# A change to a kernel

A Trainium2 kernel in raw Bass. Each change is traced through the code before it is run; then its result is given, and at the end why.

## The inputs

From the reference program:

~~~python
kernel_name = 'mk_hybrid_d1_jaxref_r8_ad1b65'
~~~

The reference program's inputs, by name, type and shape:

~~~text
L0_attn_a_x: float32 [4, 1024, 128]
L0_attn_a_w_qkv: float32 [384, 128]
L0_attn_a_b_qkv: float32 [384]
L0_attn_a_w_o: float32 [128, 128]
L0_attn_a_b_o: float32 [128]
L0_attn_b_Wq: float32 [128, 128]
L0_attn_b_bq: float32 [128]
L0_attn_b_Wk: float32 [128, 128]
L0_attn_b_bk: float32 [128]
L0_attn_b_Wv: float32 [128, 128]
L0_attn_b_bv: float32 [128]
L0_attn_b_Wo: float32 [128, 128]
L0_attn_b_bo: float32 [128]
L0_ffn_Wg: float32 [8, 128]
L0_ffn_W1: float32 [8, 352, 128]
L0_ffn_W2: float32 [8, 352, 128]
L0_ffn_W3: float32 [8, 128, 352]
~~~

## The kernel

This version passes the check below. Parts that the changes do not touch are left out, as marked.

~~~python
from contextlib import ExitStack
import concourse.bass as bass
from concourse import mybir
F32 = mybir.dt.float32
F32R = mybir.dt.float32r
U32 = mybir.dt.uint32
ALU = mybir.AluOpType
ACT = mybir.ActivationFunctionType
AX_X = mybir.AxisListType.X
P = 128
B, N, D = 4, 1024, 128
TPB = N // P
TILES = B * TPB
E, HID, TOP = 8, 352, 2
NA = 8
NB, DB = 16, 8
EPS = 1e-5
CT = 4
CHUNK = CT * P
CHUNKS = TILES // CT
PAD = CT
BLOCKS = [(0, 128), (128, 128), (256, 96)]
NBLK = len(BLOCKS)
KPC = E * NBLK
GH = 4
GPB = NB // GH
GROUPS = B * GPB
SR = P // GH
GC = GH * DB
class Chip:
    def __init__(self, nc, ctx):
        self.nc, self.ctx = nc, ctx
    def sb(self, name, shape, dt=F32):
        return self.ctx.enter_context(self.nc.sbuf_tensor(name, shape, dt))
    def sem(self, name):
        return self.ctx.enter_context(self.nc.semaphore(name))
def residual_tiles(x, first, count):
    return x[:, bass.ds(first + PAD, count), :]
def attention_a(nc, c, io):
    with ExitStack() as ctx:
        def sb(name, shape, dt=F32):
            return ctx.enter_context(nc.sbuf_tensor(name, shape, dt))
        def psum(name, shape):
            return ctx.enter_context(nc.psum_tensor(name, shape, F32))
# ... lines 45 to 59 left out
        stats = sb("a_stats", [P, TPB, 6])
# ... lines 61 to 66 left out
        x_in = c.sem("a_x_in")
# ... lines 68 to 89 left out
        block = ctx.enter_context(nc.Block())
        @block.sync
        def _(sp):
            for b in range(B):
                sp.dma_start(c.x[:, PAD + b * TPB:PAD + (b + 1) * TPB, :],
                             io["x"][b].rearrange("(p j) d -> p j d", p=P)).then_inc(x_in, 16)
        @block.scalar
        def _(act):
            for dst, src in loads:
                act.dma_start(dst[:], src).then_inc(w_in, 16)
            act.wait_ge(dve_step, TILES * 2 + 1)
            nc.scalar.activation(c.rstd[:, PAD:PAD + TILES], c.rstd[:, PAD:PAD + TILES], ACT.Sqrt).then_inc(sqrt_done, 1)
            with act.Fori(0, B) as b:
                act.wait_ge(xt_ready, b + 1)
                nc.scalar.activation(xnt[:], p_t[:], ACT.Copy).then_inc(xnt_ready, 1)
                act.wait_ge(vkwo_ready, b + 1)
                nc.scalar.activation(vk_wo[:], p_fold[:, 0:D], ACT.Copy).then_inc(vkwo_copied, 1)
                act.wait_ge(fold_ready, b + 1)
                nc.scalar.activation(fold[:], p_fold[:, D:2 * D], ACT.Copy).then_inc(fold_copied, 1)
        @block.vector
        def _(dve):
            nc.vector.memset(ones[:], 1.0)
            nc.vector.memset(c.mv[:], 0.0)
            nc.vector.memset(c.rstd[:], 1.0)
            nc.vector.memset(c.x[:, 0:PAD, :], 0.0)
            nc.vector.memset(c.x[:, PAD + TILES:, :], 0.0)
            for t in range(TILES):
                if t == 0:
                    dve.wait_ge(x_in, 16 * B)
                if t >= TPB:
                    dve.wait_ge(dve_step, 2 * (t - TPB) + 1)
                nc.vector.bn_stats(stats[:, t % TPB, :], c.x[:, PAD + t, :]).then_inc(dve_step, 1)
                dve.wait_ge(dve_step, 2 * t + 1)
                nc.vector.bn_aggr(c.mv[:, PAD + t, :], stats[:, t % TPB, :]).then_inc(dve_step, 1)
            dve.wait_ge(dve_step, 2 * TILES)
            nc.vector.tensor_scalar(c.rstd[:, PAD:PAD + TILES], c.mv[:, PAD:PAD + TILES, 1], EPS, None, ALU.add).then_inc(dve_step, 1)
            dve.wait_ge(sqrt_done, 1)
            nc.vector.reciprocal(c.rstd[:, PAD:PAD + TILES], c.rstd[:, PAD:PAD + TILES]).then_inc(rstd_ready, 1)
            dve.wait_ge(rstd_ready, 1)
            dve.wait_ge(w_in, 16 * len(loads))
            step = 2 * TILES + 1
            with dve.Fori(0, B) as b:
                with_first = b * (2 * TPB) + step
                for t in range(TPB):
                    last = nc.vector.tensor_scalar(xn[:, t, :], residual_tiles(c.x, b * TPB + t, 1)[:, 0, :],
                                                   c.mv[:, bass.ds(b * TPB + (PAD + t), 1), 0],
                                                   c.rstd[:, bass.ds(b * TPB + (PAD + t), 1)],
                                                   ALU.subtract, ALU.mult)
                last.then_inc(xn_ready, 1)
                for t in range(TPB):
                    dve.wait_ge(kv_ready, b * TPB + (t + 1))
                    if t >= 2:
                        dve.wait_ge(vk_ready, b * TPB + (t - 1))
                    nc.vector.tensor_tensor(kv[:, t % 2, :], p_kv[t % 2][:, 0:2 * D], bkv[:],
                                            ALU.add).then_inc(kv_copied, 1)
                dve.wait_ge(vk_ready, (b + 1) * TPB)
                nc.vector.tensor_tensor(vk[:], p_acc[:, 0:P], mask[:], ALU.mult).then_inc(vk_masked, 1)
                dve.wait_ge(fold_ready, b + 1)
                dve.wait_ge(fold_copied, b + 1)
                nc.vector.tensor_tensor(bias_row[:], p_fold[0:1, 2 * D:3 * D], bo[:], ALU.add).then_inc(bias_copied, 1)
                dve.wait_ge(y_ready, b + 1)
                nc.vector.tensor_tensor(residual_tiles(c.x, b * TPB, TPB), residual_tiles(c.x, b * TPB, TPB),
                                        p_y[:], ALU.add).then_inc(y_added, 1)
                nc.vector.drain()
                for t in range(TPB):
                    nc.vector.bn_stats(stats[:, t, :], residual_tiles(c.x, b * TPB + t, 1)[:, 0, :]).then_inc(dve_step, 1)
                nc.vector.drain()
                for t in range(TPB):
                    nc.vector.bn_aggr(moments[:, t, :], stats[:, t, :]).then_inc(dve_step, 1)
                nc.vector.drain()
                nc.vector.tensor_copy(c.mv[:, bass.ds(b * TPB + PAD, TPB), :], moments[:]).then_inc(moved, 1)
                dve.wait_ge(moved, b + 1)
        @block.tensor
        def _(pe):
            pe.wait_ge(w_in, 16 * len(loads))
            with pe.Fori(0, B) as b:
                pe.wait_ge(xn_ready, b + 1)
                for t in range(TPB):
                    last = nc.tensor.transpose(p_t[:, t * P:(t + 1) * P], xn[:, t, :], c.ident[:])
                last.then_inc(xt_ready, 1)
                pe.wait_ge(xnt_ready, b + 1)
                for t in range(TPB):
                    if t >= 2:
                        pe.wait_ge(kv_copied, b * TPB + (t - 1))
                    nc.tensor.matmul(p_kv[t % 2][:, 0:2 * D], xnt[:, t * P:(t + 1) * P], wkv[:],
                                     start=True, stop=True).then_inc(kv_ready, 1)
                    if t >= 1:
                        pe.wait_ge(kv_copied, b * TPB + t)
                        nc.tensor.matmul(p_acc[:, 0:P], kv[:, (t - 1) % 2, D:2 * D], kv[:, (t - 1) % 2, 0:D],
                                         start=t == 1, stop=False).then_inc(vk_ready, 1)
                pe.wait_ge(kv_copied, (b + 1) * TPB)
                nc.tensor.matmul(p_acc[:, 0:P], kv[:, (TPB - 1) % 2, D:2 * D], kv[:, (TPB - 1) % 2, 0:D],
                                 start=False, stop=True).then_inc(vk_ready, 1)
                pe.wait_ge(vk_masked, b + 1)
                nc.tensor.matmul(p_fold[:, 0:D], vk[:], wo[:], start=True, stop=True).then_inc(vkwo_ready, 1)
                pe.wait_ge(vkwo_copied, b + 1)
                nc.tensor.matmul(p_fold[:, D:2 * D], wq[:], vk_wo[:], start=True, stop=True)
                nc.tensor.matmul(p_fold[0:1, 2 * D:3 * D], bq[:], vk_wo[:], start=True, stop=True).then_inc(fold_ready, 1)
                pe.wait_ge(fold_copied, b + 1)
                pe.wait_ge(bias_copied, b + 1)
                for t in range(TPB):
                    nc.tensor.matmul(p_y[:, t, :], xnt[:, t * P:(t + 1) * P], fold[:], start=True, stop=False)
                    last = nc.tensor.matmul(p_y[:, t, :], ones[:], bias_row[:], start=False, stop=True)
                last.then_inc(y_ready, 1)
                pe.wait_ge(y_added, b + 1)
def feed_forward(nc, c, io, tag, out=None):
    WC = 2 * HID + NBLK * D
    UNROLL = 2
    MID = list(range(KPC))
    with ExitStack() as ctx:
        def sb(name, shape, dt=F32):
            return ctx.enter_context(nc.sbuf_tensor(f"{tag}_{name}", shape, dt))
        def psum(name, shape):
            return ctx.enter_context(nc.psum_tensor(f"{tag}_{name}", shape, F32))
        def sem(name):
            return c.sem(f"{tag}_{name}")
# ... lines 206 to 228 left out
        stats = sb("stats", [P, CT, 6])
# ... lines 230 to 265 left out
        stored = sem("stored")
        def three(out_ap, lhs, rhs, start=True, stop=True):
            nc.tensor.matmul(out_ap, lhs[0], rhs[0], start=start, stop=False)
            nc.tensor.matmul(out_ap, lhs[1], rhs[0], start=False, stop=False)
            return nc.tensor.matmul(out_ap, lhs[0], rhs[1], start=False, stop=stop)
        block = ctx.enter_context(nc.Block())
        @block.sync
        def _(sp):
            sp.dma_start(wg_raw[:], io["wg"]).then_inc(wg_in, 16)
            for e in range(E):
                if e >= 2:
                    sp.wait_ge(weights_ready, e)
                sp.dma_start(w_raw[:, e % 2, :], io["w_ffn"][e]).then_inc(raw_in[e % 2], 16)
            if out is not None:
                halves = TPB // CT
                rows = out.rearrange("b (p j) d -> p b j d", p=P)
                with sp.Fori(0, B) as b:
                    for h in range(halves):
                        sp.wait_ge(x_added, b * halves + (h + 2))
                        sp.dma_start(rows[:, bass.ds(b, 1), h * CT:(h + 1) * CT, :][:, 0],
                                     residual_tiles(c.x, b * TPB + h * CT, CT)).then_inc(stored, 16)
                sp.wait_ge(stored, 16 * CHUNKS)
        @block.gpsimd
        def _(pool):
            def scale(mixed, u, e, count):
                pool.wait_ge(mix_ready, mixed)
                pool.wait_ge(xwt_ready, count) if count is not None else None
                nc.gpsimd.tensor_tensor(xw[:], xn[u][:], mix[u][:, :, e:e + 1].broadcast_to([P, CT, D]),
                                        ALU.mult).then_inc(xw_ready, 1)
            scale(1, 0, 0, None)
            with pool.Fori(0, CHUNKS // UNROLL) as i:
                for u in range(UNROLL):
                    for e in range(1, E + 1):
                        done = i * (UNROLL * E) + (u * E + e)
                        if e < E:
                            scale(i * UNROLL + (u + 1), u, e, done)
                        else:
                            scale(i * UNROLL + (u + 2), 1 - u, 0, done)
        @block.scalar
        def _(act):
            act.wait_ge(var_ready, 1)
            nc.scalar.activation(c.rstd[:, PAD:PAD + TILES], c.rstd[:, PAD:PAD + TILES], ACT.Sqrt).then_inc(sqrt_ready, 1)
            act.wait_ge(wg_in, 16)
            nc.scalar.activation(wg_hi[:], wg_raw[:], ACT.Copy).then_inc(split_hi, 1)
            for e in range(E):
                act.wait_ge(raw_in[e % 2], 16 * (e // 2 + 1))
                nc.scalar.activation(w_hi[:, e, :], w_raw[:, e % 2, :], ACT.Copy).then_inc(split_hi, 1)
            def hi_of_xt(u, count):
                act.wait_ge(xt_ready, count)
                nc.scalar.activation(xt_hi[u][:], p_t[:], ACT.Copy).then_inc(xt_hi_ready, 1)
            def hi_of_xw(v, count):
                act.wait_ge(xwt_ready, count)
                nc.scalar.activation(xw_hi[v][:], p_xw[:], ACT.Copy).then_inc(xw_hi_ready, 1)
            def hi_of_hid(k, hid_count, down_count, rows):
                act.wait_ge(hid_ready, hid_count)
                act.wait_ge(down_done, down_count)
                nc.scalar.activation(hid_hi[k % 3][0:rows, :], hid[k % 3][0:rows, :], ACT.Copy).then_inc(hid_hi_ready, 1)
            hi_of_xt(0, 1)
            hi_of_xw(0, 1)
            with act.Fori(0, CHUNKS // UNROLL) as i:
                for u in range(UNROLL):
                    for k in range(KPC):
                        kk = i * (UNROLL * KPC) + (u * KPC + k)
                        e, j = k // NBLK, k % NBLK
                        rows = BLOCKS[j][1]
                        if k == 2:
                            act.wait_ge(down_done, i * (UNROLL * KPC) + (u * KPC + 4))
                            nc.scalar.activation(y_t[:], p_y[:], ACT.Copy).then_inc(y_copied, 1)
                        act.wait_ge(gate_ready, kk + 1)
                        nc.scalar.activation(gate[k % 2][0:rows, :], p_gate[k % 2][0:rows, :], ACT.Silu).then_inc(silu_done, 1)
                        hi_of_hid(k - 1, kk + 2, kk + 1, BLOCKS[(k - 1) % NBLK][1])
                        if k == 11:
                            hi_of_xt(1 - u, i * UNROLL + (u + 2))
                        if j == 1:
                            hi_of_xw((e + 1) % 2, i * (UNROLL * E) + (u * E + e + 2))
            hi_of_hid(KPC - 1, CHUNKS * KPC + 2, CHUNKS * KPC + 1, BLOCKS[-1][1])
            act.wait_ge(down_done, CHUNKS * KPC + 4)
            nc.scalar.activation(y_t[:], p_y[:], ACT.Copy).then_inc(y_copied, 1)
        STEPS = 4 * CT + 3
        @block.vector
        def _(dve):
            def step(ins):
                ins.then_inc(dve_step, 1)
            def norm(first, u):
                for t in range(CT):
# ... lines 351 to 385 left out
            PRE = 2 * CT + 3
            OWN = {13: CT, 14: 2 * CT, 17: 3 * CT}
            nc.vector.tensor_scalar(c.rstd[:, PAD:PAD + TILES], c.mv[:, PAD:PAD + TILES, 1], EPS, None, ALU.add).then_inc(var_ready, 1)
            for v in range(1, 3):
                nc.vector.memset(hid[v][:], 0.0).then_inc(hid_ready, 1)
# ... lines 391 to 395 left out
            dve.wait_ge(sqrt_ready, 1)
            nc.vector.reciprocal(c.rstd[:, PAD:PAD + TILES], c.rstd[:, PAD:PAD + TILES]).then_inc(var_ready, 1)
            dve.wait_ge(var_ready, 2)
            norm(0, 0)
# ... lines 400 to 413 left out
            with dve.Fori(0, CHUNKS // UNROLL) as i:
                for u in range(UNROLL):
                    s = i * (UNROLL * STEPS) + (u * STEPS + PRE)
                    for k in range(KPC):
# ... lines 418 to 447 left out
                        if k == 14:
                            nc.vector.tensor_copy(c.mv[:, bass.ds(i * (UNROLL * CT) + u * CT, CT), :], moments[:]).then_inc(moved, 1)
                        if k == 15:
                            copy_scores(i * UNROLL + (u + 2))
# ... lines 452 to 471 left out
        def _(pe):
            def transposes(dst, src, ready):
                for t in range(CT):
                    last = nc.tensor.transpose(dst[:, t * P:(t + 1) * P], src(t), c.ident[:])
                last.then_inc(ready, 1)
            def scores(u, count):
                pe.wait_ge(xt_lo_ready, count)
                for t in range(CT):
                    at = slice(t * P, (t + 1) * P)
                    last = three(p_score[:, t, :], (xt_hi[u][:, at], xt_lo[u][:, at]), (wg_hi[:], wg_lo[:]))
                last.then_inc(scores_ready, 1)
# ... lines 483 to 536 left out
def project_qkv(nc, c, io, tag):
    with ExitStack() as ctx:
        def sb(name, shape, dt=F32):
            return ctx.enter_context(nc.sbuf_tensor(f"{tag}_{name}", shape, dt))
        def psum(name, shape):
            return ctx.enter_context(nc.psum_tensor(f"{tag}_{name}", shape, F32))
        def sem(name):
            return c.sem(f"{tag}_{name}")
# ... lines 545 to 558 left out
        block = ctx.enter_context(nc.Block())
        @block.sync
        def _(sp):
            sp.dma_start(w[:], io["w_b"]).then_inc(w_in, 16)
            sp.dma_start(bias[:], io["b_b"]).then_inc(w_in, 16)
        @block.scalar
        def _(act):
            act.wait_ge(var_ready, 1)
            nc.scalar.activation(c.rstd[:, PAD:PAD + TILES], c.rstd[:, PAD:PAD + TILES], ACT.Sqrt).then_inc(sqrt_done, 1)
            with act.Fori(0, B // 2) as i:
                for u in range(2):
                    act.wait_ge(xt_ready, i * 2 + (u + 1))
                    nc.scalar.activation(xnt[u][:], p_t[:], ACT.Copy).then_inc(xnt_ready, 1)
        @block.vector
        def _(dve):
            nc.vector.tensor_scalar(c.rstd[:, PAD:PAD + TILES], c.mv[:, PAD:PAD + TILES, 1], EPS, None, ALU.add).then_inc(var_ready, 1)
            dve.wait_ge(sqrt_done, 1)
            nc.vector.reciprocal(c.rstd[:, PAD:PAD + TILES], c.rstd[:, PAD:PAD + TILES]).then_inc(var_ready, 1)
            dve.wait_ge(var_ready, 2)
            dve.wait_ge(w_in, 32)
            with dve.Fori(0, B // 2) as i:
                for u in range(2):
                    b = i * 2 + u
                    for t in range(TPB):
                        at = bass.ds(b * TPB + (PAD + t), 1)
                        last = nc.vector.tensor_scalar(xn[u][:, t, :], c.x[:, at, :][:, 0, :], c.mv[:, at, 0], c.rstd[:, at],
                                                       ALU.subtract, ALU.mult)
                    last.then_inc(xn_ready, 1)
                    for t in range(TPB):
                        dve.wait_ge(qkv_ready, b * TPB + (t + 1))
                        nc.vector.tensor_tensor(c.qkv[:, :, bass.ds(b * GPB + 1, GPB), t, :],
                                                p_qkv[t % 4][:, 0:3 * D].rearrange("p (a g d) -> p a g d", a=3, g=GPB),
                                                bias[:].rearrange("p (a g d) -> p a g d", a=3, g=GPB),
                                                ALU.add).then_inc(qkv_stored, 1)
        @block.tensor
        def _(pe):
            pe.wait_ge(w_in, 32)
            with pe.Fori(0, B // 2) as i:
                for u in range(2):
                    b = i * 2 + u
                    pe.wait_ge(xn_ready, b + 1)
                    for t in range(TPB):
                        last = nc.tensor.transpose(p_t[:, t * P:(t + 1) * P], xn[u][:, t, :], c.ident[:])
                    last.then_inc(xt_ready, 1)
                    pe.wait_ge(xnt_ready, b + 1)
                    for t in range(TPB):
                        if t >= 4:
                            pe.wait_ge(qkv_stored, b * TPB + (t - 3))
                        nc.tensor.matmul(p_qkv[t % 4][:, 0:3 * D], xnt[u][:, t * P:(t + 1) * P], w[:],
                                         start=True, stop=True).then_inc(qkv_ready, 1)
                    pe.wait_ge(qkv_stored, b * TPB + TPB)
def softmax_attention(nc, c, io, tag):
    SCALE = float(DB) ** -0.5
    HALF = N // 2
    QUADS = 2 * TPB
    S_TILES = TPB * GH
    LEAD = 4
    O_AT, Q_AT, K_AT, M_AT = 2, 5, 7, QUADS - 1
    with ExitStack() as ctx:
        def sb(name, shape, dt=F32):
            return ctx.enter_context(nc.sbuf_tensor(f"{tag}_{name}", shape, dt))
        def psum(name, shape):
            return ctx.enter_context(nc.psum_tensor(f"{tag}_{name}", shape, F32))
        def sem(name):
            return c.sem(f"{tag}_{name}")
        q_nat = [sb(f"q_nat{u}", [P, TPB, GH, SR]) for u in range(2)]
        k_nat = sb("k_nat", [P, TPB, GH, SR])
        q_t = sb("q_t", [P, N], F32R)
        k_t = [sb(f"k_t{u}", [P, N], F32R) for u in range(2)]
        qm_t = [sb(f"qm_t{u}", [P, N], F32R) for u in range(2)]
        q_pad = [sb(f"q_pad{u}", [P, GH, N], F32R) for u in range(2)]
        k_pad = [sb(f"k_pad{u}", [P, GH, N], F32R) for u in range(2)]
        v_nat = [sb(f"v_nat{u}", [P, TPB, GH, 32]) for u in range(2)]
        row_max = [sb(f"row_max{u}", [P, TPB, GH]) for u in range(2)]
        prob = [sb(f"prob{n}", [P, HALF]) for n in range(2 * GH)]
        o_t = sb("o_t", [P, N])
        o_den = sb("o_den", [P, TPB, GH])
        p_s = [psum(f"p_s{u}", [P, N]) for u in range(2)]
        p_e = [psum(f"p_e{u}", [P, HALF]) for u in range(2)]
        p_o = psum("p_o", [P, N])
        hi_ready = sem("hi_ready")
        stack_ready = sem("stack_ready")
        v_ready = sem("v_ready")
# ... lines 642 to 649 left out
        s_ready = sem("s_ready")
# ... lines 651 to 656 left out
        exp_done = sem("exp_done")
        pv_done = sem("pv_done")
        o_copied = sem("o_copied")
# ... lines 660 to 677 left out
        FIRST = [("q", 0, 0), ("k", 0, 0)] + [("s", 0, n) for n in range(LEAD)]
        ALL = FIRST + [x for g in range(GROUPS + 1) for x in users(g)] + [("o", GROUPS - 1, 0)]
        PLACE = {x: n for n, x in enumerate(ALL) if x is not None}
        FREED = {"s": (max_done, S_TILES, 0), "q": (qt_copied, 1, 0), "k": (kt_copied, 1, 0),
                 "m": (qm_copied, 1, 0), "o": (o_done, 1, 1)}
        def count(group, shift, per, k):
            return group * per + (shift * per + k + 1)
        block = ctx.enter_context(nc.Block())
        def steps(eng, body):
            body(0, 0)
            with eng.Fori(0, (GROUPS - 2) // 2) as i:
                for u in range(2):
                    body(i * 2 + (1 + u), 3 + u)
            body(GROUPS - 1, GROUPS - 1)
            body(GROUPS, GROUPS)
        @block.sync
        def _(sp):
            def pads(dst, src, done):
                for h in range(GH):
                    rows = slice(SR * h, SR * (h + 1))
                    sp.dma_start(dst[rows, h, :].bitcast(F32), src[rows, :].bitcast(F32)).then_inc(done, 16)
            def step(g, r):
                if r < GROUPS:
                    sp.wait_ge(v_ready, count(g, 0, 1, 0))
                    sp.wait_ge(kt_copied, count(g, 0, 1, 0))
                    pads(k_pad[r % 2], k_t[r % 2], k_pad_in)
                if r + 1 < GROUPS:
                    sp.wait_ge(qt_copied, count(g, 1, 1, 0))
                    pads(q_pad[(r + 1) % 2], q_t, q_pad_in)
            sp.wait_ge(zeroed, 4)
            sp.wait_ge(q_pad_zeroed, 1)
            sp.wait_ge(qt_copied, 1)
            pads(q_pad[0], q_t, q_pad_in)
            steps(sp, step)
        @block.gpsimd
        def _(pool):
            def stack(g, r):
                u = r % 2
                q = c.qkv[:, 0, bass.ds(g + 1, 1), :, :][:, 0].rearrange("p t (h d) -> p t h d", h=GH)
                k = c.qkv[:, 1, bass.ds(g + 1, 1), :, :][:, 0].rearrange("p t (h d) -> p t h d", h=GH)
                pool.wait_ge(hi_ready, count(g, 0, 2, 0))
                nc.gpsimd.tensor_tensor(q_nat[u][:, :, :, DB:2 * DB], q, q_nat[u][:, :, :, 0:DB], ALU.subtract)
                nc.gpsimd.tensor_copy(q_nat[u][:, :, :, 2 * DB:3 * DB], q_nat[u][:, :, :, 0:DB])
                nc.gpsimd.memset(q_nat[u][:, :, :, 3 * DB:3 * DB + 2], 0.0).then_inc(stack_ready, 1)
                pool.wait_ge(hi_ready, count(g, 0, 2, 1))
                nc.gpsimd.tensor_tensor(k_nat[:, :, :, 2 * DB:3 * DB], k, k_nat[:, :, :, 0:DB], ALU.subtract)
                nc.gpsimd.tensor_copy(k_nat[:, :, :, DB:2 * DB], k_nat[:, :, :, 0:DB]).then_inc(stack_ready, 1)
            def values(g, r):
                v = c.qkv[:, 2, bass.ds(g + 1, 1), :, :][:, 0].rearrange("p t (h d) -> p t h d", h=GH)
                nc.gpsimd.tensor_copy(v_nat[r % 2][:, :, :, 0:DB], v).then_inc(v_ready, 1)
            def step(g, r):
                if r + 1 < GROUPS:
                    stack(g + 1, r + 1)
                elif r < GROUPS:
                    pool.wait_ge(pv_done, count(g, -2, QUADS, QUADS - 1))
                if r < GROUPS:
                    values(g, r)
            for u in range(2):
                nc.gpsimd.memset(q_nat[u][:, :, :, 3 * DB:], 0.0)
                nc.gpsimd.memset(v_nat[u][:, :, :, DB:], 0.0).then_inc(zeroed, 1)
            nc.gpsimd.memset(k_nat[:, :, :, 3 * DB:], 0.0).then_inc(zeroed, 1)
            pool.wait_ge(zeroed, 3)
            for u in range(2):
                nc.gpsimd.memset(v_nat[u][:, :, :, DB:DB + 1], 1.0)
            nc.gpsimd.memset(k_nat[:, :, :, 3 * DB:3 * DB + 2], 1.0)
            for u in range(2):
                last = nc.gpsimd.memset(k_pad[u][:].bitcast(F32), 0.0)
            last.then_inc(zeroed, 1)
            stack(0, 0)
            steps(pool, step)
        @block.scalar
        def _(act):
            def his(g, r):
                for n, dst in enumerate((q_nat[r % 2], k_nat)):
                    src = c.qkv[:, n, bass.ds(g + 1, 1), :, :][:, 0].rearrange("p t (h d) -> p t h d", h=GH)
                    nc.scalar.activation(dst[:, :, :, 0:DB].bitcast(F32R), src, ACT.Copy).then_inc(hi_ready, 1)
            def place(x):
                return p_s[PLACE[x] % 2]
            def q_copy(g, r):
                act.wait_ge(qt_ready, count(g, 0, 1, 0))
                if r > 0:
                    act.wait_ge(q_pad_in, count(g, -1, 64, 63))
                nc.scalar.activation(q_t[:], place(("q", r, 0))[:], ACT.Copy).then_inc(qt_copied, 1)
            def k_copy(g, r):
                act.wait_ge(kt_ready, count(g, 0, 1, 0))
                nc.scalar.activation(k_t[r % 2][:], place(("k", r, 0))[:], ACT.Copy).then_inc(kt_copied, 1)
            def step(g, r):
                for q in range(QUADS):
                    for h in range(GH):
                        if r > 0:
                            e = 4 * q + h
                            act.wait_ge(st_ready, count(g, -1, 4 * QUADS, e))
                            nc.scalar.activation(prob[(q % 2) * GH + h][:], p_e[e % 2][:], ACT.Exp,
                                                 scale=SCALE).then_inc(exp_done, 1)
                        if h == 0 and r + 1 < GROUPS:
                            if q == 1:
                                if r == 0:
                                    act.wait_ge(kt_ready, 1)
                                his(g + 1, r + 1)
                            if q == Q_AT + 1:
                                q_copy(g + 1, r + 1)
                            if q == K_AT + 1:
                                k_copy(g + 1, r + 1)
                if r < GROUPS:
                    act.wait_ge(qm_ready, count(g, 0, 1, 0))
                    nc.scalar.activation(qm_t[r % 2][:], place(("m", r, 0))[:], ACT.Copy).then_inc(qm_copied, 1)
                if r > 0:
                    act.wait_ge(pv_done, count(g, -1, QUADS, QUADS - 1))
                    nc.scalar.activation(o_t[:], p_o[:], ACT.Copy).then_inc(o_copied, 1)
            act.wait_ge(zeroed, 3)
            his(0, 0)
            q_copy(0, 0)
            k_copy(0, 0)
            steps(act, step)
        @block.vector
        def _(dve):
            def tile_max(group, shift, r, n):
                dve.wait_ge(s_ready, count(group, shift, S_TILES, n))
                nc.vector.reduce_max(row_max[(r + shift) % 2][:, n // GH, n % GH:n % GH + 1],
                                     p_s[PLACE[("s", r + shift, n)] % 2][:], AX_X).then_inc(max_done, 1)
            def normalize(g, r):
                src = p_s[PLACE[("o", r, 0)] % 2][:].rearrange("p (t h s) -> p t h s", t=TPB, h=GH)
                dve.wait_ge(ot_ready, count(g, 1, 1, 0))
                nc.vector.reciprocal(o_den[:], src[:, :, :, DB]).then_inc(den_done, 1)
                dve.wait_ge(den_done, count(g, 1, 1, 0))
                nc.vector.tensor_tensor(c.qkv[:, 0, bass.ds(g + 1, 1), :, :][:, 0].rearrange("p t (h d) -> p t h d", h=GH),
                                        src[:, :, :, 0:DB], o_den[:].unsqueeze(3).broadcast_to([P, TPB, GH, DB]),
                                        ALU.mult).then_inc(o_done, 1)
            def step(g, r):
                u = r % 2
                for q in range(QUADS):
                    for n in (2 * q, 2 * q + 1):
                        if n + LEAD < S_TILES:
                            if r < GROUPS:
                                tile_max(g, 0, r, n + LEAD)
                        elif r + 1 < GROUPS:
                            tile_max(g, 1, r, n + LEAD - S_TILES)
                        if n + LEAD == S_TILES - 1 and r < GROUPS:
                            dve.wait_ge(max_done, count(g, 0, S_TILES, S_TILES - 1))
                            nc.vector.tensor_scalar(q_nat[u][:, :, :, 3 * DB].bitcast(F32R), row_max[u][:], -1.0, None,
                                                    ALU.mult).then_inc(neg_hi, 1)
                            dve.wait_ge(neg_hi, count(g, 0, 1, 0))
                            nc.vector.scalar_tensor_tensor(
                                out=q_nat[u][:, :, :, 3 * DB + 1].bitcast(F32R), in0=row_max[u][:], scalar=-1.0,
                                in1=q_nat[u][:, :, :, 3 * DB], op0=ALU.mult, op1=ALU.subtract).then_inc(m_ready, 1)
                    if q == O_AT and r > 0:
                        normalize(g - 2, r - 2)
            for u in range(2):
                last = nc.vector.memset(q_pad[u][:].bitcast(F32), 0.0)
            last.then_inc(q_pad_zeroed, 1)
            nc.vector.memset(o_t[:], 1.0).then_inc(o_copied, 1)
            for n in range(LEAD):
                tile_max(0, 0, 0, n)
            steps(dve, step)
            normalize(GROUPS - 1, GROUPS - 1)
        @block.tensor
        def _(pe):
            def place(group, shift, x):
                n = PLACE[x]
                before = [m for m in range(n % 2, n, 2) if ALL[m] is not None]
                if before:
                    kind, at, k = ALL[before[-1]]
                    freed, per, late = FREED[kind]
                    if (kind, at) != ("o", -1) or True:
                        pe.wait_ge(freed, count(group, at - (x[1] - shift) + late, per, k))
                return p_s[n % 2]
            def transposes(dst, src, ready):
                for t in range(TPB):
                    last = nc.tensor.transpose(dst[:, t * P:(t + 1) * P], src(t), c.ident[:])
                last.then_inc(ready, 1)
            def scores(g, r, shift, n):
                u, t, h = (r + shift) % 2, n // GH, n % GH
                if n == 0:
                    pe.wait_ge(q_pad_in, count(g, shift, 64, 63))
                    pe.wait_ge(kt_copied, count(g, shift, 1, 0))
                dst = place(g, shift, ("s", r + shift, n))
                for half in range(2):
                    last = nc.tensor.matmul(dst[:, half * HALF:(half + 1) * HALF], q_pad[u][:, h, t * P:(t + 1) * P],
                                            k_t[u][:, half * HALF:(half + 1) * HALF], start=True, stop=True)
                last.then_inc(s_ready, 1)
            def scores_t(g, r, q, h):
                u, e, blk, half = (r - 1) % 2, 4 * q + h, q // 2, q % 2
                if e == 0:
                    pe.wait_ge(qm_copied, count(g, -1, 1, 0))
                    pe.wait_ge(k_pad_in, count(g, -1, 64, 63))
                if r > 1 or e >= 2:
                    if e >= 2:
                        pe.wait_ge(exp_done, count(g, -1, 4 * QUADS, e - 2))
                nc.tensor.matmul(p_e[e % 2][:], k_pad[u][:, h, blk * P:(blk + 1) * P],
                                 qm_t[u][:, half * HALF:(half + 1) * HALF], start=True, stop=True).then_inc(st_ready, 1)
            def output(g, r, q):
                u, blk, half = (r - 1) % 2, q // 2, q % 2
                if q == 0:
                    pe.wait_ge(v_ready, count(g, -1, 1, 0))
                    pe.wait_ge(o_copied, count(g, -1, 1, 0))
                pe.wait_ge(exp_done, count(g, -1, 4 * QUADS, 4 * q + 3))
                for h in range(GH):
                    last = nc.tensor.matmul(p_o[32 * h:32 * (h + 1), half * HALF:(half + 1) * HALF],
                                            v_nat[u][:, blk, h, :], prob[(q % 2) * GH + h][:],
                                            start=blk == 0, stop=blk == TPB - 1)
                last.then_inc(pv_done, 1)
            def stack_t(g, r, shift, kind, src, stacked, ready):
                pe.wait_ge(stack_ready, count(g, shift, 2, stacked))
                transposes(place(g, shift, (kind, r + shift, 0)), src, ready)
            def step(g, r):
                for q in range(QUADS):
                    for n in range(2):
                        if r > 0:
                            scores_t(g, r, q, 2 * n)
                            scores_t(g, r, q, 2 * n + 1)
                        tile = 2 * q + n + LEAD
                        if tile < S_TILES:
                            if r < GROUPS:
                                scores(g, r, 0, tile)
                        elif r + 1 < GROUPS:
                            scores(g, r, 1, tile - S_TILES)
                    if q == O_AT and r > 0:
                        pe.wait_ge(o_copied, count(g, -1, 1, 0))
                        transposes(place(g, -2, ("o", r - 2, 0)), lambda t: o_t[:, t * P:(t + 1) * P], ot_ready)
                    if q == Q_AT and r + 1 < GROUPS:
                        stack_t(g, r, 1, "q", lambda t: q_nat[(r + 1) % 2][:, t], 0, qt_ready)
                    if q == K_AT and r + 1 < GROUPS:
                        stack_t(g, r, 1, "k", lambda t: k_nat[:, t], 1, kt_ready)
                    if q == M_AT and r < GROUPS:
                        pe.wait_ge(m_ready, count(g, 0, 1, 0))
                        transposes(place(g, 0, ("m", r, 0)), lambda t: q_nat[r % 2][:, t], qm_ready)
                    if r > 0 and q >= 1:
                        output(g, r, q - 1)
                if r > 0:
                    output(g, r, QUADS - 1)
            stack_t(0, 0, 0, "q", lambda t: q_nat[0][:, t], 0, qt_ready)
            stack_t(0, 0, 0, "k", lambda t: k_nat[:, t], 1, kt_ready)
            for n in range(LEAD):
                scores(0, 0, 0, n)
            steps(pe, step)
            pe.wait_ge(o_copied, GROUPS + 1)
            transposes(place(GROUPS - 1, 0, ("o", GROUPS - 1, 0)), lambda t: o_t[:, t * P:(t + 1) * P], ot_ready)
def project_out(nc, c, io, tag):
    with ExitStack() as ctx:
        def sb(name, shape, dt=F32):
            return ctx.enter_context(nc.sbuf_tensor(f"{tag}_{name}", shape, dt))
        def psum(name, shape):
            return ctx.enter_context(nc.psum_tensor(f"{tag}_{name}", shape, F32))
        def sem(name):
            return c.sem(f"{tag}_{name}")
        w = sb("w", [P, D])
        bias = sb("bias", [1, D])
        ones = sb("ones", [1, P])
        o = [sb(f"o{u}", [P, TPB, D]) for u in range(2)]
        o_t = [sb(f"o_t{u}", [P, N]) for u in range(2)]
        stats = sb("stats", [P, TPB, 6])
        moments = sb("moments", [P, TPB, 2])
        p_t = [psum(f"p_t{u}", [P, N]) for u in range(2)]
# ... lines 931 to 940 left out
        block = ctx.enter_context(nc.Block())
        @block.sync
        def _(sp):
            sp.dma_start(w[:], io["wo_b"]).then_inc(w_in, 16)
            sp.dma_start(bias[:], io["bo_b"]).then_inc(w_in, 16)
        @block.scalar
        def _(act):
            with act.Fori(0, B // 2) as i:
                for u in range(2):
                    b = i * 2 + u
                    nc.scalar.activation(o[u][:].rearrange("p t (g d) -> p g t d", g=GPB),
                                         c.qkv[:, 0, bass.ds(b * GPB + 1, GPB), :, :], ACT.Copy).then_inc(gathered, 1)
                for u in range(2):
                    act.wait_ge(t_ready, i * 2 + (u + 1))
                    nc.scalar.activation(o_t[u][:], p_t[u][:], ACT.Copy).then_inc(t_copied, 1)
        @block.vector
        def _(dve):
            nc.vector.memset(ones[:], 1.0).then_inc(ones_ready, 1)
            with dve.Fori(0, B // 2) as i:
                for u in range(2):
                    b = i * 2 + u
                    dve.wait_ge(y_ready, b + 1)
                    nc.vector.tensor_tensor(residual_tiles(c.x, b * TPB, TPB), residual_tiles(c.x, b * TPB, TPB),
                                            p_y[u][:], ALU.add).then_inc(x_added, 1)
                    nc.vector.drain()
                    for t in range(TPB):
                        nc.vector.bn_stats(stats[:, t, :], residual_tiles(c.x, b * TPB + t, 1)[:, 0, :]).then_inc(counted, 1)
                    nc.vector.drain()
                    for t in range(TPB):
                        nc.vector.bn_aggr(moments[:, t, :], stats[:, t, :]).then_inc(counted, 1)
                    nc.vector.drain()
                    nc.vector.tensor_copy(c.mv[:, bass.ds(b * TPB + PAD, TPB), :], moments[:]).then_inc(moved, 1)
                    dve.wait_ge(moved, b + 1)
        @block.tensor
        def _(pe):
            pe.wait_ge(w_in, 32)
            pe.wait_ge(ones_ready, 1)
            with pe.Fori(0, B // 2) as i:
                for u in range(2):
                    pe.wait_ge(gathered, i * 2 + (u + 1))
                    for t in range(TPB):
                        last = nc.tensor.transpose(p_t[u][:, t * P:(t + 1) * P], o[u][:, t, :], c.ident[:])
                    last.then_inc(t_ready, 1)
                for u in range(2):
                    pe.wait_ge(t_copied, i * 2 + (u + 1))
                    for t in range(TPB):
                        nc.tensor.matmul(p_y[u][:, t, :], o_t[u][:, t * P:(t + 1) * P], w[:], start=True, stop=False)
                        last = nc.tensor.matmul(p_y[u][:, t, :], ones[:], bias[:], start=False, stop=True)
                    last.then_inc(y_ready, 1)
                for u in range(2):
                    pe.wait_ge(x_added, i * 2 + (u + 1))
def load_only(nc, c, io):
    with ExitStack() as ctx:
        stats = ctx.enter_context(nc.sbuf_tensor("l_stats", [P, TILES, 6], F32))
        x_in = c.sem("l_x_in"); st = c.sem("l_st")
        block = ctx.enter_context(nc.Block())
        @block.sync
        def _(sp):
            for b in range(B):
                sp.dma_start(c.x[:, PAD + b * TPB:PAD + (b + 1) * TPB, :],
                             io["x"][b].rearrange("(p j) d -> p j d", p=P)).then_inc(x_in, 16)
            sp.dma_start(c.ident[:], io["ident"]).then_inc(x_in, 16)
            sp.dma_start(c.iota[:], io["iota"]).then_inc(x_in, 16)
        @block.vector
        def _(dve):
            nc.vector.memset(c.x[:, 0:PAD, :], 0.0)
            nc.vector.memset(c.x[:, PAD + TILES:, :], 0.0)
            nc.vector.memset(c.mv[:], 0.0)
            nc.vector.memset(c.rstd[:], 1.0).then_inc(st, 1)
            dve.wait_ge(st, 1)
            dve.wait_ge(x_in, 16 * B + 32)
            for t in range(TILES):
                nc.vector.bn_stats(stats[:, t, :], c.x[:, PAD + t, :]).then_inc(st, 1)
            dve.wait_ge(st, TILES + 1)
            for t in range(TILES):
                nc.vector.bn_aggr(c.mv[:, PAD + t, :], stats[:, t, :]).then_inc(st, 1)
def store(nc, c, out):
    with ExitStack() as ctx:
        stored = c.sem("stored")
        block = ctx.enter_context(nc.Block())
        @block.sync
        def _(sp):
            for b in range(B):
                sp.dma_start(out[b].rearrange("(p j) d -> p j d", p=P),
                             c.x[:, PAD + b * TPB:PAD + (b + 1) * TPB, :]).then_inc(stored, 16)
            sp.wait_ge(stored, 16 * B)
def program(nc, io, out, phases="AFBF"):
    with ExitStack() as ctx:
        c = Chip(nc, ctx)
        c.x = c.sb("x", [P, TILES + 2 * PAD, D])
        c.mv = c.sb("mean_var", [P, TILES + 2 * PAD, 2])
        c.rstd = c.sb("rstd", [P, TILES + 2 * PAD])
        c.ident = c.sb("ident", [P, P])
        c.iota = c.sb("iota", [P, E])
        for n, ph in enumerate(phases):
            if ph == "A":
                attention_a(nc, c, io)
            if ph == "L":
                load_only(nc, c, io)
            if ph == "B":
                with nc.sbuf_tensor("qkv", [P, 3, GROUPS + 1, TPB, GC], F32) as qkv:
                    c.qkv = qkv
                    project_qkv(nc, c, io, "q")
                    softmax_attention(nc, c, io, "s")
                    project_out(nc, c, io, "o")
            if ph == "F":
                feed_forward(nc, c, io, f"f{n}", out if n == len(phases) - 1 else None)
        if phases[-1] != "F":
            store(nc, c, out)
def layouts(a):
    import numpy as np
    g = {k: np.asarray(v) for k, v in a.items()}
    w_qkv, b_qkv = g["L0_attn_a_w_qkv"], g["L0_attn_a_b_qkv"]
    wo_a = g["L0_attn_a_w_o"].T.reshape(NA, D // NA, D).transpose(1, 0, 2).reshape(D, D)
    w_ffn = np.zeros((E, D, 2 * HID + NBLK * D), np.float32)
    w_ffn[:, :, 0:HID] = g["L0_ffn_W1"].transpose(0, 2, 1)
    w_ffn[:, :, HID:2 * HID] = g["L0_ffn_W2"].transpose(0, 2, 1)
    for j, (first, rows) in enumerate(BLOCKS):
        w_ffn[:, 0:rows, 2 * HID + j * D:2 * HID + (j + 1) * D] = g["L0_ffn_W3"][:, :, first:first + rows].transpose(0, 2, 1)
    io = {
        "x": g["L0_attn_a_x"],
        "wkv_a": w_qkv[D:].T, "wq_a": w_qkv[:D], "wo_a": wo_a,
        "bkv_a": np.broadcast_to(b_qkv[D:], (P, 2 * D)), "bq_a": b_qkv[:D, None],
        "bo_a": g["L0_attn_a_b_o"][None, :],
        "head_mask": (np.arange(P)[:, None] % NA == np.arange(P)[None, :] % NA).astype(np.float32),
        "ident": np.eye(P, dtype=np.float32),
        "w_b": np.concatenate([g[f"L0_attn_b_W{n}"] for n in "qkv"], 1),
        "b_b": np.broadcast_to(np.concatenate([g[f"L0_attn_b_b{n}"] for n in "qkv"]), (P, 3 * D)),
        "wo_b": g["L0_attn_b_Wo"], "bo_b": g["L0_attn_b_bo"][None, :],
        "wg": g["L0_ffn_Wg"].T,
        "w_ffn": w_ffn,
        "iota": np.broadcast_to(np.arange(E, dtype=np.float32), (P, E)),
    }
    return {k: np.ascontiguousarray(v) for k, v in io.items()}
def kernel(**inputs):
# ... lines 1076 to 1079 left out
    io = {k: nc.dram_tensor(f"in_{k}", v.shape, F32, kind="ExternalInput").ap() for k, v in arrays.items()}
    out = nc.dram_tensor("out", (B, N, D), F32, kind="ExternalOutput").ap()
# ... lines 1082 to 1085 left out
~~~

## The check

Each version is built for the chip and then run in the instruction-level simulator with its race detector on. The run must end, and the outputs must be finite and agree with the reference within bounds. A version can fail by a data race, a semaphore race, a deadlock, NaN or inf, wrong values, a read of memory that it has not written, or a refusal by the build. The simulator fills memory that was never written with NaN and refuses most reads of bytes that still belong to an earlier tile.

## Change 1, to the kernel above

~~~diff
--- before.py
+++ after.py
@@ -613,6 +613,9 @@
     QUADS = 2 * TPB
     S_TILES = TPB * GH
     LEAD = 4
+    TURNS = [("scores_t", 0, 0), ("scores", 0, 0), ("scores", 0, 1), ("scores_t", 1, 0), ("output", 0, 0),
+             ("scores_t", 2, 0), ("scores", 1, 0), ("scores", 1, 1), ("scores_t", 3, 0), ("output", 0, 1)]
+    PARTS = sum(kind == "output" for kind, _, _ in TURNS)
     O_AT, Q_AT, K_AT, M_AT = 2, 5, 7, QUADS - 1
     with ExitStack() as ctx:
         def sb(name, shape, dt=F32):
@@ -785,6 +788,7 @@
                     act.wait_ge(pv_done, count(g, -1, QUADS, QUADS - 1))
                     nc.scalar.activation(o_t[:], p_o[:], ACT.Copy).then_inc(o_copied, 1)
             act.wait_ge(zeroed, 3)
+            nc.scalar.activation(prob[0][:, 0:GH], c.ident[:, 0:GH], ACT.Exp)
             his(0, 0)
             q_copy(0, 0)
             k_copy(0, 0)
@@ -845,16 +849,17 @@
                 for t in range(TPB):
                     last = nc.tensor.transpose(dst[:, t * P:(t + 1) * P], src(t), c.ident[:])
                 last.then_inc(ready, 1)
-            def scores(g, r, shift, n):
+            def scores(g, r, shift, n, half):
                 u, t, h = (r + shift) % 2, n // GH, n % GH
-                if n == 0:
+                x = ("s", r + shift, n)
+                if n == 0 and half == 0:
                     pe.wait_ge(q_pad_in, count(g, shift, 64, 63))
                     pe.wait_ge(kt_copied, count(g, shift, 1, 0))
-                dst = place(g, shift, ("s", r + shift, n))
-                for half in range(2):
-                    last = nc.tensor.matmul(dst[:, half * HALF:(half + 1) * HALF], q_pad[u][:, h, t * P:(t + 1) * P],
-                                            k_t[u][:, half * HALF:(half + 1) * HALF], start=True, stop=True)
-                last.then_inc(s_ready, 1)
+                dst = place(g, shift, x) if half == 0 else p_s[PLACE[x] % 2]
+                ins = nc.tensor.matmul(dst[:, half * HALF:(half + 1) * HALF], q_pad[u][:, h, t * P:(t + 1) * P],
+                                       k_t[u][:, half * HALF:(half + 1) * HALF], start=True, stop=True)
+                if half == 1:
+                    ins.then_inc(s_ready, 1)
             def scores_t(g, r, q, h):
                 u, e, blk, half = (r - 1) % 2, 4 * q + h, q // 2, q % 2
                 if e == 0:
@@ -865,32 +870,38 @@
                         pe.wait_ge(exp_done, count(g, -1, 4 * QUADS, e - 2))
                 nc.tensor.matmul(p_e[e % 2][:], k_pad[u][:, h, blk * P:(blk + 1) * P],
                                  qm_t[u][:, half * HALF:(half + 1) * HALF], start=True, stop=True).then_inc(st_ready, 1)
-            def output(g, r, q):
+            def output(g, r, q, part):
                 u, blk, half = (r - 1) % 2, q // 2, q % 2
-                if q == 0:
-                    pe.wait_ge(v_ready, count(g, -1, 1, 0))
-                    pe.wait_ge(o_copied, count(g, -1, 1, 0))
-                pe.wait_ge(exp_done, count(g, -1, 4 * QUADS, 4 * q + 3))
+                if part == 0:
+                    if q == 0:
+                        pe.wait_ge(v_ready, count(g, -1, 1, 0))
+                        pe.wait_ge(o_copied, count(g, -1, 1, 0))
+                    pe.wait_ge(exp_done, count(g, -1, 4 * QUADS, 4 * q + 3))
+                cols = HALF // PARTS
                 for h in range(GH):
-                    last = nc.tensor.matmul(p_o[32 * h:32 * (h + 1), half * HALF:(half + 1) * HALF],
-                                            v_nat[u][:, blk, h, :], prob[(q % 2) * GH + h][:],
-                                            start=blk == 0, stop=blk == TPB - 1)
-                last.then_inc(pv_done, 1)
+                    last = nc.tensor.matmul(p_o[32 * h:32 * (h + 1), half * HALF + part * cols:half * HALF + (part + 1) * cols],
+                                            v_nat[u][:, blk, h, :], prob[(q % 2) * GH + h][:, part * cols:(part + 1) * cols],
+                                            start=blk == 0 and part == 0, stop=blk == TPB - 1,
+                                            skip_group_check=PARTS > 1)
+                if part == PARTS - 1:
+                    last.then_inc(pv_done, 1)
             def stack_t(g, r, shift, kind, src, stacked, ready):
                 pe.wait_ge(stack_ready, count(g, shift, 2, stacked))
                 transposes(place(g, shift, (kind, r + shift, 0)), src, ready)
             def step(g, r):
                 for q in range(QUADS):
-                    for n in range(2):
-                        if r > 0:
-                            scores_t(g, r, q, 2 * n)
-                            scores_t(g, r, q, 2 * n + 1)
-                        tile = 2 * q + n + LEAD
-                        if tile < S_TILES:
-                            if r < GROUPS:
-                                scores(g, r, 0, tile)
-                        elif r + 1 < GROUPS:
-                            scores(g, r, 1, tile - S_TILES)
+                    for kind, n, half in TURNS:
+                        if kind == "scores_t" and r > 0:
+                            scores_t(g, r, q, n)
+                        if kind == "scores":
+                            tile = 2 * q + n + LEAD
+                            if tile < S_TILES:
+                                if r < GROUPS:
+                                    scores(g, r, 0, tile, half)
+                            elif r + 1 < GROUPS:
+                                scores(g, r, 1, tile - S_TILES, half)
+                        if kind == "output" and r > 0 and q >= 1:
+                            output(g, r, q - 1, half)
                     if q == O_AT and r > 0:
                         pe.wait_ge(o_copied, count(g, -1, 1, 0))
                         transposes(place(g, -2, ("o", r - 2, 0)), lambda t: o_t[:, t * P:(t + 1) * P], ot_ready)
@@ -901,14 +912,14 @@
                     if q == M_AT and r < GROUPS:
                         pe.wait_ge(m_ready, count(g, 0, 1, 0))
                         transposes(place(g, 0, ("m", r, 0)), lambda t: q_nat[r % 2][:, t], qm_ready)
-                    if r > 0 and q >= 1:
-                        output(g, r, q - 1)
                 if r > 0:
-                    output(g, r, QUADS - 1)
+                    for part in range(PARTS):
+                        output(g, r, QUADS - 1, part)
             stack_t(0, 0, 0, "q", lambda t: q_nat[0][:, t], 0, qt_ready)
             stack_t(0, 0, 0, "k", lambda t: k_nat[:, t], 1, kt_ready)
             for n in range(LEAD):
-                scores(0, 0, 0, n)
+                scores(0, 0, 0, n, 0)
+                scores(0, 0, 0, n, 1)
             steps(pe, step)
             pe.wait_ge(o_copied, GROUPS + 1)
             transposes(place(GROUPS - 1, 0, ("o", GROUPS - 1, 0)), lambda t: o_t[:, t * P:(t + 1) * P], ot_ready)
@@ -989,42 +1000,7 @@
                     last.then_inc(y_ready, 1)
                 for u in range(2):
                     pe.wait_ge(x_added, i * 2 + (u + 1))
-def load_only(nc, c, io):
-    with ExitStack() as ctx:
-        stats = ctx.enter_context(nc.sbuf_tensor("l_stats", [P, TILES, 6], F32))
-        x_in = c.sem("l_x_in"); st = c.sem("l_st")
-        block = ctx.enter_context(nc.Block())
-        @block.sync
-        def _(sp):
-            for b in range(B):
-                sp.dma_start(c.x[:, PAD + b * TPB:PAD + (b + 1) * TPB, :],
-                             io["x"][b].rearrange("(p j) d -> p j d", p=P)).then_inc(x_in, 16)
-            sp.dma_start(c.ident[:], io["ident"]).then_inc(x_in, 16)
-            sp.dma_start(c.iota[:], io["iota"]).then_inc(x_in, 16)
-        @block.vector
-        def _(dve):
-            nc.vector.memset(c.x[:, 0:PAD, :], 0.0)
-            nc.vector.memset(c.x[:, PAD + TILES:, :], 0.0)
-            nc.vector.memset(c.mv[:], 0.0)
-            nc.vector.memset(c.rstd[:], 1.0).then_inc(st, 1)
-            dve.wait_ge(st, 1)
-            dve.wait_ge(x_in, 16 * B + 32)
-            for t in range(TILES):
-                nc.vector.bn_stats(stats[:, t, :], c.x[:, PAD + t, :]).then_inc(st, 1)
-            dve.wait_ge(st, TILES + 1)
-            for t in range(TILES):
-                nc.vector.bn_aggr(c.mv[:, PAD + t, :], stats[:, t, :]).then_inc(st, 1)
-def store(nc, c, out):
-    with ExitStack() as ctx:
-        stored = c.sem("stored")
-        block = ctx.enter_context(nc.Block())
-        @block.sync
-        def _(sp):
-            for b in range(B):
-                sp.dma_start(out[b].rearrange("(p j) d -> p j d", p=P),
-                             c.x[:, PAD + b * TPB:PAD + (b + 1) * TPB, :]).then_inc(stored, 16)
-            sp.wait_ge(stored, 16 * B)
-def program(nc, io, out, phases="AFBF"):
+def program(nc, io, out):
     with ExitStack() as ctx:
         c = Chip(nc, ctx)
         c.x = c.sb("x", [P, TILES + 2 * PAD, D])
@@ -1032,21 +1008,13 @@
         c.rstd = c.sb("rstd", [P, TILES + 2 * PAD])
         c.ident = c.sb("ident", [P, P])
         c.iota = c.sb("iota", [P, E])
-        for n, ph in enumerate(phases):
-            if ph == "A":
-                attention_a(nc, c, io)
-            if ph == "L":
-                load_only(nc, c, io)
-            if ph == "B":
-                with nc.sbuf_tensor("qkv", [P, 3, GROUPS + 1, TPB, GC], F32) as qkv:
-                    c.qkv = qkv
-                    project_qkv(nc, c, io, "q")
-                    softmax_attention(nc, c, io, "s")
-                    project_out(nc, c, io, "o")
-            if ph == "F":
-                feed_forward(nc, c, io, f"f{n}", out if n == len(phases) - 1 else None)
-        if phases[-1] != "F":
-            store(nc, c, out)
+        attention_a(nc, c, io)
+        feed_forward(nc, c, io, "f1")
+        with nc.sbuf_tensor("qkv", [P, 3, GROUPS + 1, TPB, GC], F32) as c.qkv:
+            project_qkv(nc, c, io, "q")
+            softmax_attention(nc, c, io, "s")
+            project_out(nc, c, io, "o")
+        feed_forward(nc, c, io, "f2", out)
 def layouts(a):
     import numpy as np
     g = {k: np.asarray(v) for k, v in a.items()}
~~~

### Trace

1. Diff, in order:
   - `TURNS` (ten entries) and `PARTS` are added; counting "output" entries gives PARTS = 2.
   - ACT gains one Exp from `c.ident[:, 0:GH]` into `prob[0][:, 0:GH]`, with no increment.
   - `scores` takes `half`; `place` runs on half 0 only and `s_ready` rises on half 1 only. Buffers are `p_s`.
   - `output` takes `part`; it writes 256 columns of `p_o` and reads 256 of `prob`. `start` needs part 0, `pv_done` rises on the last part, and `skip_group_check` is passed.
   - `step` on PE walks `TURNS`; `output(q-1)` moves from after the stack transposes to inside the turns.
   - The tail and prologue call both parts and both halves.
   - `load_only`, `store` and `phases` go; `program` calls the phases directly.

2. Warm-up Exp: who wrote its source, and who else touches its destination? `c.ident` feeds transposes in `attention_a` and `project_qkv`, both earlier blocks; the `loads` list is left out. The removed `load_only` ran only for phase "L", absent from the default "AFBF". The operands are fp32 SBUF [128,4], legal for ACT; the results are 1 and e, finite. The destination is next written by the Exp at r=1, q=0, h=0. That Exp waits `st_ready`, which depends through `qm_copied` and `qt_copied` on later ACT instructions. The Trainium skill's PSUM page calls the ScalarE queue strict FIFO, and this semaphore chain also lies between the two writes. PE reads `prob[0]` only after `exp_done` 4. The neighbour `his(0, 0)` touches other tensors. No reader meets the warm-up bytes.

3. `scores` halves: can half 1 write an unreleased buffer? The turns hold `("scores", 0, 0), ("scores", 0, 1)` adjacent, and likewise for n=1; the prologue does the same for n=0..3. Half 0 performs `pe.wait_ge(freed, ...)`, and half 1 selects `p_s[PLACE[x] % 2]`, the same buffer. Each [128,1024] fp32 buffer is two banks, one per half. `s_ready` rises once per tile, so DVE's `count(group, shift, S_TILES, n)` holds, and in-order PE completion covers half 0. The q=0 trip takes tiles 4 and 5; q=13 takes 30 and 31; q=14 starts tile 0 of the next group with its `q_pad_in` and `kt_copied` waits in half 0. This closes.

4. `p_o` accumulation: do two parts in one bank damage each other? The bank is `half`, the quadrant is h. At q=0: blk 0, half 0. Part 0 has start=True for each h, clears bits for bank 0 × quadrant h, and overwrites columns 0..255. Part 1 has start=False on columns 256..511. The Trainium skill's PSUM page says `first_mm` clears the whole 2 KiB bank on the quadrants written, and a later unflagged matmul overwrites where bits are clear. Nothing writes that bank between the parts except part 0 itself, in other columns, so part 1 overwrites. At q=1, bank 1 gets the same treatment. At q=2 (blk 1) both parts add. At q=14 and 15, blk=7 and both stop. Had part 1 also started, its clear would have made part 0's next addition an overwrite; `blk == 0 and part == 0` avoids that. Column pairing also agrees: `prob` slice part*256 goes to half*512+part*256. Values are the same sums. `skip_group_check=PARTS > 1` is the builder argument that accompanies the two interleaved groups; its definition is not in the printed code.

5. `prob` reuse: may Exp at quad q overwrite what `output(q-2)` reads? Both output parts of q-2 sit in the turns of step q-1, part 1 as the last turn. `scores_t(q, 0)` is issued later, and the tensor engine page of the Trainium skill says matmuls complete in program order. ACT's Exp at q waits `st_ready` for 4q+h. For q=2, Exp 8 follows matmul 8, which follows `output(0, part 1)`. Last trip: output(14) is inside step 15 and output(15) in the tail, both before the next group's `scores_t(0,0)`. Ordered everywhere.

6. Counts on `pv_done`: one increment per q on part 1, so 16 per group. ACT's `count(g, -1, QUADS, QUADS - 1)` is 16g, reached only after output(15) part 1. Pool's final-group wait and the v_nat reuse chain (ACT o_t copy, then `his`, then `hi_ready`, then Pool `stack`, then `values`) keep their meaning. `p_o` rewriting at r=2 waits `o_copied` ≥ 2 in part 0 of q=0, after ACT's copy at the end of r=1. Part 1 follows on the same queue.

7. Deadlock from the new order: does `output(q-1, 0)` block matmuls ACT needs? It needs Exp 4(q-1)+3, whose producer matmul was issued in step q-1. The preceding `scores_t(q,1)`, e=4q+1, already waits for index 4q-1, the same Exp. For q=1, both need count 4 within the group. Next, `scores` now stands between `scores_t` 0 and 1. At q=6, ACT runs Exp 24, then `q_copy`. `scores_t(6,0)`, e=24, is issued before either score tile, so Exp 24 can finish and `q_copy` can release the "q" slot whichever tile follows it (`users` is left out). `qt_ready` comes from the step 5 transposes, issued before step 6. At q=8 the same holds for Exp 32 and `k_copy`. `scores_t(6,2)` needs Exp 24, which precedes `q_copy` on ACT. No cycle.

8. Moved outputs against the transposes: at q=2, 5, 7, 15 output now precedes the "o", "q", "k", "m" transposes. These wait for `o_copied`, `stack_ready`, `m_ready` and slot releases; none needs a later instruction of the same step on PE. At q=15 "m" still precedes output(15), while ACT finishes Exp 63, copies "m", then waits `pv_done`. The order of `p_s` users is unaltered. DVE's `tile_max` and `normalize` order still matches.

9. Edges: r=0 skips `scores_t` and output; r=GROUPS=16 skips scores by `r < GROUPS` and `r + 1 < GROUPS`, yet runs both output parts, then the tail. `p_e[e % 2]` keeps e order 0,1,2,3 within a quad and its e-2 wait. For e=0 and 1 of the next group, PE's `qm_copied` wait follows all earlier Exps on ACT.

10. `program`: tags "f1" and "f2" remain distinct, and the old ones were "f1" and "f3". `as c.qkv` is legal Python and binds before use. The order A, F, B, F and the `out` on the last F match the default. The call inside `kernel` is left out.

11. Weighing: the riskiest access is part 1's unflagged write at blk 0, closed by part 0's `start` over the same bank and quadrant. The Exp write into `prob[0]` closes through the st_ready chain. Remaining doubt lies in the hidden call and the builder argument. The forecast is a pass.

Verdict before the run: it passes the check (chance of passing: 90 in 100).

### Result

The version passed the check.

## Why change 1 passed

A near version failed with a data race:

~~~text
RaceCondition: Single-core race (core 0)
WRITE(s_k_nat) without proper synchronization with prior op READ(s_k_nat) which is Activation instruction #506, but this WRITE is only synchronized with Activation instructions through #505.
Prior Instruction I-3633 : ACT Activation wait:S[s_zeroed]>=3 out=[dt.float32@s_prob0_set:[[512, 128], [1, 4]]] in=[dt.float32@s_k_nat_set+24:[[1024, 128], [32, 4]], 0, 1, 0] func=ActivationFunctionType.Exp 
Current Instruction I-3529 :  PL Memset out=[dt.float32@s_k_nat_set+24:[[1024, 128], [32, 32], [1, 2]]] mode=Const constant=1065353216 
~~~

From that version to this one (the hunks that bear on the fault; 6 others are left out):

~~~diff
--- before.py
+++ after.py
@@ -786,5 +789,5 @@
                     nc.scalar.activation(o_t[:], p_o[:], ACT.Copy).then_inc(o_copied, 1)
             act.wait_ge(zeroed, 3)
-            nc.scalar.activation(prob[0][:, 0:GH], k_nat[:, 0, :, 3 * DB], ACT.Exp)
+            nc.scalar.activation(prob[0][:, 0:GH], c.ident[:, 0:GH], ACT.Exp)
             his(0, 0)
             q_copy(0, 0)
@@ -867,15 +871,19 @@
                 nc.tensor.matmul(p_e[e % 2][:], k_pad[u][:, h, blk * P:(blk + 1) * P],
                                  qm_t[u][:, half * HALF:(half + 1) * HALF], start=True, stop=True).then_inc(st_ready, 1)
-            def output(g, r, q):
+            def output(g, r, q, part):
                 u, blk, half = (r - 1) % 2, q // 2, q % 2
-                if q == 0:
-                    pe.wait_ge(v_ready, count(g, -1, 1, 0))
-                    pe.wait_ge(o_copied, count(g, -1, 1, 0))
-                pe.wait_ge(exp_done, count(g, -1, 4 * QUADS, 4 * q + 3))
+                if part == 0:
+                    if q == 0:
+                        pe.wait_ge(v_ready, count(g, -1, 1, 0))
+                        pe.wait_ge(o_copied, count(g, -1, 1, 0))
+                    pe.wait_ge(exp_done, count(g, -1, 4 * QUADS, 4 * q + 3))
+                cols = HALF // PARTS
                 for h in range(GH):
-                    last = nc.tensor.matmul(p_o[32 * h:32 * (h + 1), half * HALF:(half + 1) * HALF],
-                                            v_nat[u][:, blk, h, :], prob[(q % 2) * GH + h][:],
-                                            start=blk == 0, stop=blk == TPB - 1)
-                last.then_inc(pv_done, 1)
+                    last = nc.tensor.matmul(p_o[32 * h:32 * (h + 1), half * HALF + part * cols:half * HALF + (part + 1) * cols],
+                                            v_nat[u][:, blk, h, :], prob[(q % 2) * GH + h][:, part * cols:(part + 1) * cols],
+                                            start=blk == 0 and part == 0, stop=blk == TPB - 1,
+                                            skip_group_check=PARTS > 1)
+                if part == PARTS - 1:
+                    last.then_inc(pv_done, 1)
             def stack_t(g, r, shift, kind, src, stacked, ready):
                 pe.wait_ge(stack_ready, count(g, shift, 2, stacked))
~~~

The easiest place to break was the added warm-up Exp on ACT. It carries no increment, so no other engine can wait on it directly, and its operands decide whether any wait is needed. Here it reads `c.ident[:, 0:GH]`, which no printed instruction of `softmax_attention` writes; there it is otherwise only an input of PE transposes.

The near version read `k_nat[:, 0, :, 3 * DB]` after `act.wait_ge(zeroed, 3)`. Pool raises `zeroed` to 3 with the zeroing memset of `k_nat`, and then issues `nc.gpsimd.memset(k_nat[:, :, :, 3 * DB:3 * DB + 2], 1.0)`. Nothing makes Pool wait for the ACT read. The message names exactly that pair: Activation I-3633 reading `s_k_nat`, and the Pool Memset I-3529 with constant 1065353216, which is 1.0. The rule, from the message, is that a write must be synchronized with the prior read of the same bytes.

The destination `prob[0]` is rewritten only by ACT's own later Exps, first the one at r=1, q=0, h=0, which waits on `st_ready`, and PE reads it after `exp_done`.

The second risk is the split of `output`: `start=blk == 0 and part == 0` clears the bank's quadrant once, so part 1 overwrites its own 256 columns, as the PSUM page describes.

The trace in hindsight. The forecast was right. Step 2 decided it, by asking who writes the Exp's source and destination; step 4 closed the bank split. Recounted: PARTS is 2, parts are 256 columns, `pv_done` rises 16 per group, and at q=13 the tiles are 30 and 31. Step 7's order holds: `scores_t(6,0)` precedes both score tiles, so Exp 24 can finish before `q_copy`. The pass settles, for the simulator, the doubts about `skip_group_check` and the call inside `kernel`; step 2 leaned on the unseen `loads` for who fills `c.ident`, and step 7 on the unseen `users`. Behaviour on a chip: not run.

To carry over. When an added warm-up instruction has no increment, check every later write to the bytes it reads: a wait for an earlier write, such as `zeroed` at 3, does not hold back the next write by the same engine.
